# Two-layer graph attention over 8192 nodes with a guarded fast path

A Trainium2 kernel in raw Bass, and a series of changes to it. Each change is traced through the code, then its result is given.

The fast path gathers adjacency pieces by indirect DMA into six `adj_in` buffers; ScalarE turns each piece into edge bytes in `pack_bytes` and, on the layer 0 passes, sums the mask into `cnt`. VectorE transposes the bytes into a ring of five edge blocks and forms weight tiles as `max(r, rho)` times the edge, which TensorE multiplies with the folded features into PSUM. For layer 0, `scales` builds `inv` from the row sums and the joined edge counts, and `scaled` adds `hr`; layer 1 divides by the row sum and adds the residual from `x_mid`. Semaphores written by hand order the engines, and `verdict` in `path` records whether a general path has to redo the work.

## The inputs

The reference program's inputs, by name, type and shape:

~~~text
x: float32 [8192, 128]
adj: int32 [8192, 8192]
L0_gnn_W: float32 [128, 128]
L0_gnn_a: float32 [256, 1]
L1_gnn_W: float32 [128, 128]
L1_gnn_a: float32 [256, 1]
~~~

## The kernel

This version passes the check below. Parts that the changes do not touch are left out, as marked.

~~~python
from contextlib import ExitStack
import concourse.bass as bass
from concourse import mybir
ALU = mybir.AluOpType
ACT = mybir.ActivationFunctionType
AX = mybir.AxisListType
F32 = mybir.dt.float32
BF16 = mybir.dt.bfloat16
U8 = mybir.dt.uint8
U16 = mybir.dt.uint16
I32 = mybir.dt.int32
N = 8192
F = 128
P = 128
T = N // P
FZ = F + 1
HZ = F + 3
ALPHA = 0.2
THR = 1e-4
EPS = 1e-5
CH = 2048
NC = N // CH
SLOTS = 2
BP = P // 4
ADJS = 3
ACCS = 3
UJ = 8
U = T // UJ
UC = U // NC
Q = 16
QT = T // Q
QN = QT * P
XP = 8
XQ = 4
UN = 6
LEAD = 4
LOOPS = (T - LEAD) // UN
G = 8
GW = G * P
NG = T // G
BK = 4
HALVES = 2
COLS = 2
LC = N // BK // COLS
CT = T // COLS
SBT = 8
SUBS = CT // SBT
NSUB = T // SBT
PIECES = HALVES * BK * BK
ORDER = [3, 0, 1, 2, 4, 5, 6, 7]
KEPT = COLS * ORDER[0]
PASSES = list(range(NG * COLS)) + [KEPT + 1] + [COLS * g + c for g in ORDER[1:] for c in range(COLS)]
NA = 6
ER = 5
RING = 4
FOLDS = 8
CB = CH // P
HALF = 0.5
FAST_SPREAD = 85.0
SHIFT = 30.0
MARGIN = 0.01
SMALL = 1e-30
NEVER = 1e30
def kernel_program(nc, x, adj, W0, a0, W1, a1, out):
    ctx = ExitStack()
    def sb(name, shape, dt=F32):
        return ctx.enter_context(nc.sbuf_tensor(name, shape, dt))
    def ps(name, cols):
        return ctx.enter_context(nc.psum_tensor(name, [P, cols], F32))
    sems = {}
    def sem(name):
        if name not in sems:
            sems[name] = ctx.enter_context(nc.semaphore(name))
        return sems[name]
    with ctx:
        arena = sb("arena", [P, 5 * N])
        def part(start, size):
            return arena[:, start:start + size]
# ... lines 79 to 84 left out
        h_all = sb("h_all", [P, T, HZ])
        half_step = sb("half_step", [P, 1])
        piece_rows = sb("piece_rows", [P, T * BK * COLS], I32)
        ident = sb("ident", [P, P])
        ones = sb("ones", [P, P])
        one_each = sb("one_each", [P, BP])
        a_three = sb("a_three", [P, 3])
        a_threes = [a_three, sb("a_three1", [P, 3])]
        W_exts = [sb(f"W_ext{i}", [P, F + 4]) for i in range(2)]
        WT = sb("WT", [P, P])[:]
# ... lines 95 to 100 left out
        extreme_diag = sb("extreme_diag", [P, 3])
        z_sums = sb("z_sums", [P, XP])
        z_sum_all = sb("z_sum_all", [P, 1])[:]
        verdict = sb("verdict", [P, 1])
        sd_next = sb("sd_next", [P, T, 3])
        rows_of = sb("rows_of", [P, BK, P])
        cnt = [sb(f"cnt{i}", [P, BK, G, COLS]) for i in range(2)]
        quarter_counts = sb("quarter_counts", [P, BK, G])
        inv = sb("inv", [P, G])
        fl = sb("fl", [P, G])
        mean_row = sb("mean_row", [P, F])
        sd_col = sb("sd_col", [P, T, 3])
        D_col = sb("D_col", [P, T])
        rho_col = sb("rho_col", [P, T])
        r_col = sb("r_col", [P, T])
        low_exp = sb("low_exp", [P, 2])
        at_risk = sb("at_risk", [P, T])
        path = sb("path", [P, 1], I32)
        warm = sb("warm", [P, 4])
        lin = sb("lin", [P, T])
        top = sb("top", [P, 1])
        low = sb("low", [P, 1])
        base = sb("base", [P, 1])
        exp_bias = sb("exp_bias", [P, 3])
        flag = sb("flag", [P, 3])
        z_part = sb("z_part", [P, SLOTS, NC])
        cnt_part = sb("cnt_part", [P, SLOTS, NC])
        v_part = sb("v_part", [P, NC])
        v_top = sb("v_top", [P, 4])
        neg_m = sb("neg_m", [P, SLOTS])
        z_sum = sb("z_sum", [P, UN])
        n_edges = sb("n_edges", [P, UN])
        theta = sb("theta", [P, UN])
        scale = sb("scale", [P, UN])
        empty = sb("empty", [P, UN])
        x_res = rows_of[:, 0:ACCS, :]
        h_res = st[:].rearrange("p t k -> p (t k)").rearrange("p (b f) -> p b f", f=F)
# ... lines 138 to 142 left out
        def bank(i, banks=1):
            return psum[:, i * 512:(i + banks) * 512]
# ... lines 145 to 147 left out
        x_mid = nc.dram_tensor("x_mid", [N, F], F32, kind="Internal").ap()
        h_mid = nc.dram_tensor("h_mid", [N, F], F32, kind="Internal").ap()
        r_mid = nc.dram_tensor("r_mid", [1, N], F32, kind="Internal").ap()
        h1_mid = nc.dram_tensor("h1_mid", [NG - 1, P, GW], F32, kind="Internal").ap()
        d_mid = nc.dram_tensor("d_mid", [1, N], F32, kind="Internal").ap()
        edgesT = nc.dram_tensor("edgesT", [SUBS, P, SBT * GW], U8, kind="Internal").ap()
        packs = [part(h * CT * P, CT * P) for h in range(HALVES)]
        pack_bytes = [w.bitcast(U8).rearrange("p (a w k) -> p k a w", a=BK, k=BK) for w in packs]
        pack_words = [w.rearrange("p (a m j) -> p m a j", a=BK, j=BP) for w in packs]
        edges = part(2 * N, ER * SBT * GW // 4)
        edge_words = edges.rearrange("p (s b h i) -> p s h b i", s=ER, b=SBT, h=HALVES)
        edge_bytes = edges.bitcast(U8).rearrange("p (s b n k) -> p s b k n", s=ER, b=SBT, k=BK)
        edge_blocks = edges.bitcast(U8).rearrange("p (s w) -> p s w", s=ER)
        adj_in = [part(4 * N - (NA - i) * LC, LC).bitcast(I32) for i in range(NA)]
        assert 2 * N + ER * SBT * GW // 4 <= 4 * N - NA * LC
        adj_in_loaded = [sem(f"adj_in_loaded{i}") for i in range(NA)]
        masked = sem("masked")
        turned = sem("edges_turned")
# ... lines 166 to 234 left out
        TP = T // XP
        def tiles(ap):
            return ap.rearrange("p (t f) -> p t f", t=G)
        def eight_of(ap, i):
            return ap.rearrange("(g p t) f -> g p t f", g=NG, p=P)[i]
        def quarters(ap, i):
            c, t = divmod(i * TP, CT)
            four = ap.rearrange("(c b t j) f -> c b j t f", c=COLS, b=BK, j=BP)
            return [(slice(b * BP, (b + 1) * BP), four[c, b, :, t:t + TP, :]) for b in range(BK)]
        def part_of(layer, i):
            return slice(i * TP, (i + 1) * TP)
        def zT_ps(layer, i):
            return bank(2 * (i % 2) if layer == 0 else 4 * (i % 2), 2)
        def h_ps(layer, i, half):
            b = 4 + 2 * half if layer == 0 else 4 * (i % 2) + 2 * (1 - half)
            return bank(b, 2).rearrange("p (t c) -> p t c", c=256)[:, :, 0:HZ]
        def half_of(i, half):
            return slice(i * TP + half * TP // 2, i * TP + (half + 1) * TP // 2)
# ... lines 253 to 257 left out
        def acc_tile(g, k):
            b = bank(g % 2 * (G // 2) + k // 2)
            return b[:, k % 2 * 256:k % 2 * 256 + FZ]
        def sums_of(g):
            four = bank(g % 2 * (G // 2), G // 2).rearrange("p (k c) -> p k c", c=256)
            return four[:, :, F]
        def counts_at(g):
            return bank(g % 2 * (G // 2))[:, 160:160 + G]
        def r_of(layer, g):
            row = g if layer == 0 else ORDER[g]
            r = r_ps if g == 0 else r_row[:, row * GW:(row + 1) * GW]
            return r.rearrange("p (k n) -> p k n", k=BK)
        def piece(n):
            g, c = divmod(PASSES[n // PIECES], COLS)
            r = n % PIECES
            h, k, a = r // (BK * BK), r // BK % BK, r % BK
            return g, c, h, k, a
        def load_piece(pool, n):
            g, c, h, k, a = piece(n)
            if n >= NA:
                pool.wait_ge(masked, n - NA + 1)
            column = ((g * G + 2 * k + h) * BK + a) * COLS + c
            pool.indirect_dma_start(adj_in[n % NA], None, adj_pieces,
                                    bass.IndirectOffsetOnAxis(ap=piece_rows[:, column:column + 1], axis=0))\
                .then_inc(adj_in_loaded[n % NA], 16)
        def mask_piece(act, n):
            g, c, h, k, a = piece(n)
            act.wait_ge(adj_in_loaded[n % NA], 16 * (n // NA + 1))
            if n >= PIECES and k == 0 and a == 0:
                act.wait_ge(turned, turn_number(n // PIECES - 1, h, SUBS - 1))
            into = cnt[g % 2][:, a, 2 * k + h, c:c + 1] if n < NG * COLS * PIECES else None
            nc.scalar.activation(pack_bytes[h][:, k, a], adj_in[n % NA], ACT.Sign, bias=half_step[:, 0:1],
                                 accum_out=into).then_inc(masked, 1)
        def turn_number(turn, h, s):
            return turn * HALVES * SUBS + h * SUBS + s + 1
        def place(turn, s):
            return (turn if turn < NG * COLS else turn + 1) * SUBS + s
        def slot(place):
            return place % ER
        def turn_edges(dve, turn, h, s):
            at = place(turn, s)
            if s == 0:
                dve.wait_ge(masked, turn * PIECES + (h + 1) * BK * BK)
            if at // SUBS in (KEPT + 1, KEPT + 2):
                dve.wait_ge(edges_stored, 16 * SUBS)
            nc.vector.transpose(edge_words[:, slot(at), h],
                                pack_words[h][:, s * SBT:(s + 1) * SBT])\
                .then_inc(turned, 1)
        def pool_fast(pool):
            steps = [0]
            def step(ins):
                steps[0] += 1
                ins.then_inc(index_made, 1)
                pool.wait_ge(index_made, steps[0])
# ... lines 312 to 332 left out
        def load_x(eng, i, which):
            for q, block in quarters(x, i)[2 * which:2 * which + 2]:
                eng.dma_start(x_all[q, part_of(0, i), :], block).then_inc(x_loaded[i], 16)
        def sync_fast(sp):
            def load_weights(layer, W_in, a_in):
                sp.dma_start(W_exts[layer][:, 0:F], W_in).then_inc(w_loaded[layer], 16)
                sp.dma_start(a_threes[layer][:, 0:1], a_in[0:F, :]).then_inc(w_loaded[layer], 16)
                sp.dma_start(a_threes[layer][:, 1:2], a_in[F:2 * F, :]).then_inc(w_loaded[layer], 16)
            def store_kept(s):
                sp.wait_ge(turned, turn_number(KEPT, HALVES - 1, s))
                sp.dma_start(edgesT[s], edge_blocks[:, slot(place(KEPT, s))]).then_inc(edges_stored, 16)
            def load_kept(s):
                at = NG * NSUB + s
                sp.wait_ge(formed, (at - ER + 1) * SBT)
                sp.dma_start(edge_blocks[:, slot(at)], edgesT[s]).then_inc(edges_loaded, 16)
            def store_x(g):
                sp.wait_ge(out_ready, g + 1)
                sp.dma_start(eight_of(x_mid, g), tiles(ye)).then_inc(x_stored, 16)
            def load_xr(g):
                if g >= 1:
                    sp.wait_ge(z_turned[1], g)
                for q, block in quarters(x, g):
                    sp.dma_start(tiles(xr)[q], block).then_inc(xr_loaded, 16)
            def store_h1(i):
                sp.wait_ge(h_kept[1], 2 * (i + 1))
                sp.dma_start(h1_mid[i], ye).then_inc(h1_stored, 16)
            def store_r(layer):
                sp.wait_ge(rows_ready, layer + 1)
                sp.dma_start(r_mid.rearrange("o (t p) -> (o t) p", p=P), r_rows[0:T, :]).then_inc(r_stored, 16)
                sp.wait_ge(r_stored, 16 * (layer + 1))
            def load_r(i, c):
                sp.dma_start(r_row[:, c], r_mid[:, c].partition_broadcast(P)).then_inc(r_loaded[i], 16)
# ... lines 365 to 381 left out
            def store_out(g):
                sp.wait_ge(acc_read, NG + g + 1)
                for q, block in quarters(out, ORDER[g]):
                    sp.dma_start(block, tiles(xo)[q]).then_inc(out_stored, 16)
            def load_residual(g):
                if g >= 1:
                    sp.wait_ge(acc_read, NG + g)
                sp.dma_start(tiles(xr), eight_of(x_mid, ORDER[g])).then_inc(res_loaded, 16)
# ... lines 390 to 395 left out
            for i in range(NG - 1):
                sp.dma_start(h_all[:, part_of(1, i), 0:F], h1_mid[i].rearrange("p (t f) -> p t f", f=F))\
                    .then_inc(h1_loaded, 16)
            store_x(NG - 1)
            store_r(1)
            load_r(2, slice(0, N))
            sp.wait_ge(x_stored, 16 * NG)
            sp.wait_ge(z_turned[1], NG)
            for g in range(NG):
                load_residual(g)
                if g >= 1:
                    store_out(g - 1)
            store_out(NG - 1)
            sp.wait_ge(out_stored, 16 * BK * NG)
        def scalar_fast(act):
            def deviation(layer, no, c):
                act.wait_ge(var_ready[layer], no + 1)
                nc.scalar.activation(std[:, c], var[:, c], ACT.Sqrt).then_inc(std_ready[layer], 1)
            def warm_up(i, function):
                nc.scalar.activation(warm[:, i:i + 1], ones[:, 0:1], function)
            def keep_first_zT(i):
                act.wait_ge(z_turned[0], i + 1)
                if i >= 2:
                    act.wait_ge(h_done[0], 2 * (i - 1))
                nc.scalar.activation(zTs[i % 2], zT_ps(0, i), ACT.Relu).then_inc(zT_ready[0], 1)
            def keep_zT(i):
                act.wait_ge(z_turned[1], i + 1)
                nc.scalar.activation(yy, zT_ps(1, i), ACT.Relu, accum_out=z_sums[:, i:i + 1])\
                    .then_inc(zT_ready[1], 1)
            def keep_h(i):
                if i < NG - 1:
                    act.wait_ge(x_stored, 16 * (i + 1))
                for half in range(2):
                    act.wait_ge(h_done[1], 2 * i + half + 1)
                    ps = h_ps(1, i, half)
                    nc.scalar.activation(sd_next[:, half_of(i, half), :], ps[:, :, F:F + 3], ACT.Identity)\
                        .then_inc(sd_kept, 1)
                    into = tiles(ye)[:, half * TP // 2:(half + 1) * TP // 2, :] if i < NG - 1 \
                        else h_all[:, half_of(i, half), 0:F]
                    nc.scalar.activation(into, ps[:, :, 0:F], ACT.Identity).then_inc(h_kept[1], 1)
            def elu(g):
                act.wait_ge(acc_read, g + 1)
                if g >= 1:
                    act.wait_ge(h1_stored, 16 * g)
                nc.scalar.activation(ye, yy, ACT.Relu, scale=-1.0).then_inc(y_neg_ready, 1)
                act.wait_ge(y_neg_ready, g + 1)
                nc.scalar.activation(ye, ye, ACT.Exp, scale=-1.0).then_inc(y_exp_ready, 1)
            def make_hr(g):
                act.wait_ge(h_folded, g + 1)
                if g >= 1:
                    act.wait_ge(acc_read, g)
                for t in range(G):
                    b = g * G + t
                    last = nc.scalar.activation(tiles(hr)[:, t, :], h_all[:, b, 0:F], ACT.Identity,
                                                scale=D_inv[:, b:b + 1])
                last.then_inc(hr_ready, 1)
            def exps(layer):
                d = sds[layer][:, :, 1]
                act.wait_ge(lin_ready, layer + 1)
                nc.scalar.activation(r_col[:], lin[:], ACT.Exp, scale=ALPHA - 1.0).then_inc(r_ready, 1)
                nc.scalar.activation(D_col[:], d, ACT.Exp, scale=ALPHA, bias=exp_bias[:, 0:1])
                nc.scalar.activation(rho_col[:], d, ACT.Exp, scale=1.0 - ALPHA, bias=exp_bias[:, 1:2])\
                    .then_inc(exps_ready, 1)
                if layer == 0:
                    nc.scalar.activation(D_inv[:], d, ACT.Exp, scale=-ALPHA, bias=exp_bias[:, 2:3])
                    nc.scalar.activation(low_exp[:, 0:1], low[:], ACT.Exp, scale=ALPHA, bias=exp_bias[:, 0:1])
                    nc.scalar.activation(low_exp[:, 1:2], low[:], ACT.Exp, scale=1.0 - ALPHA, bias=exp_bias[:, 1:2])
            zT_at = {3: 0, 4: 1, 7: 2, 8: 3}
            for i in range(XP):
                load_x(act, i, 1)
            act.wait_ge(set_up, 1)
            warm_up(0, ACT.Sqrt)
            deviation(0, 0, slice(0, T // 2))
            for i in range(PIECES):
                if i == 6:
                    deviation(0, 1, slice(T // 2, T))
                    warm_up(1, ACT.Exp)
                if i in zT_at:
                    keep_first_zT(zT_at[i])
                if i == PIECES - 2:
                    exps(0)
                mask_piece(act, i)
            for s in range(1, NG * COLS + 1):
                for i in range(PIECES):
                    if s % COLS == 0 and i == 8:
                        make_hr(s // COLS - 1)
                    if s % COLS == 0 and s >= 4 and i == 18:
                        deviation(1, s // COLS - 2, part_of(1, s // COLS - 2))
                    if s % COLS == 0 and s >= 4 and i == 29:
                        keep_zT(s // COLS - 2)
                    mask_piece(act, s * PIECES + i)
                    if s % COLS == 0 and s >= 4 and i == PIECES - 1:
                        keep_h(s // COLS - 2)
                    if s % COLS == 1 and s >= 3 and i == BK * BK:
                        elu((s - 3) // COLS)
            elu(NG - 1)
            warm_up(2, ACT.Sqrt)
            deviation(1, NG - 1, part_of(1, NG - 1))
            warm_up(3, ACT.Exp)
            keep_zT(NG - 1)
            keep_h(NG - 1)
            exps(1)
            for n in range((NG * COLS + 1) * PIECES, len(PASSES) * PIECES):
                mask_piece(act, n)
        def tensor_fast(pe):
            def join_counts(g):
                pe.wait_ge(quartered, g + 1)
                for a in range(BK):
                    last = nc.tensor.matmul(counts_at(g), rows_of[:, a, :], quarter_counts[:, a, :],
                                            start=False, stop=(a == BK - 1), skip_group_check=True)
                last.then_inc(counted, 1)
            def turn_W(layer):
                pe.wait_ge(w_loaded[layer], 48)
                if layer == 1:
                    pe.wait_ge(WT_ready, 1)
                nc.tensor.transpose(bank(6)[:, 0:P], W_exts[layer][:, 0:F], ident[:]).then_inc(W_turned, 1)
            def join_Wa(layer):
                pe.wait_ge(WT_ready, layer + 1)
                if layer == 1:
                    pe.wait_ge(W_ext_ready, 1)
                nc.tensor.matmul(bank(7)[:, 0:3], WT, a_threes[layer][:], start=True, stop=True).then_inc(Wa_done, 1)
# ... lines 517 to 535 left out
            def spread(layer):
                pe.wait_ge(extremes_ready, layer + 1)
                nc.tensor.transpose(spread_ps[0:3, 0:P], extremes, ident[:]).then_inc(extremes_turned, 1)
                pe.wait_ge(extreme_ready, layer + 1)
                nc.tensor.matmul(spread_ps[:, P:P + 3], ones[0:3, :], extreme_diag[0:3, :], start=True, stop=True)\
                    .then_inc(extreme_spread, 1)
                pe.wait_ge(diag_ready, layer + 1)
                for i in range(2):
                    c = slice(i * 512, (i + 1) * 512)
                    last = nc.tensor.matmul(r_ps[:, c], ones[:], r_diag[:, c], start=True, stop=True)
                last.then_inc(r_spread, 1)
                nc.tensor.transpose(rT_ps[0:T, 0:P], r_col[:], ident[:]).then_inc(r_turned, 1)
            def sum_tiles(layer, g):
                for j in range(T):
# ... lines 550 to 567 left out
                    elif g == 0 and j == 8:
# ... lines 569 to 571 left out
                        pe.wait_ge(risk_ready, 1)
                        nc.tensor.matmul(risk_ps[:, 0:1], ones[:], flag[:, 0:1], start=True, stop=True)\
                            .then_inc(risk_spread, 1)
            pe.wait_ge(ident_made, 2)
# ... lines 576 to 594 left out
        def vector_fast(dve):
            def link(ins):
                links[0] += 1
                ins.then_inc(chain, 1)
                dve.wait_ge(chain, links[0])
            def keep_WT(layer):
                dve.wait_ge(W_turned, layer + 1)
                nc.vector.tensor_copy(WT, bank(6)[:, 0:P]).then_inc(WT_ready, 1)
                dve.wait_ge(Wa_done, layer + 1)
                nc.vector.tensor_copy(W_exts[layer][:, F:F + 3], bank(7)[:, 0:3]).then_inc(W_ext_ready, 1)
            def statistics(source, i):
                for t in range(TP):
                    last = nc.vector.bn_stats(st[:, i * TP + t, :], source[:, t, :])
                return last
            def variance(layer, c):
                nc.vector.tensor_tensor(mean[:, c], st[:, c, 1], st[:, c, 4], ALU.add)
                nc.vector.tensor_tensor(tmp[:, c], st[:, c, 1], st[:, c, 4], ALU.subtract)
                link(nc.vector.tensor_tensor(var[:, c], st[:, c, 2], st[:, c, 5], ALU.add))
                nc.vector.tensor_scalar(mean[:, c], mean[:, c], 0.5, None, ALU.mult)
                link(nc.vector.tensor_tensor(tmp[:, c], tmp[:, c], tmp[:, c], ALU.mult))
                link(nc.vector.scalar_tensor_tensor(var[:, c], tmp[:, c], F / 4.0, var[:, c], ALU.mult, ALU.add))
# ... lines 616 to 631 left out
            def x_part(i):
                return x_all[:, part_of(0, i), :]
            def first_statistics(i):
                dve.wait_ge(x_loaded[i], 16 * BK)
                return statistics(x_part(i), i)
            def keep_zT(i):
                dve.wait_ge(z_turned[0], i + 1)
                if i >= 2:
                    dve.wait_ge(h_done[0], 2 * (i - 1))
                nc.vector.tensor_scalar(zTs[i % 2], zT_ps(0, i), 0.0, None, ALU.max).then_inc(zT_ready[0], 1)
            def keep_h(i):
                for half in range(2):
                    dve.wait_ge(h_done[0], 2 * i + half + 1)
                    nc.vector.tensor_copy(h_all[:, half_of(i, half), :], h_ps(0, i, half)).then_inc(h_kept[0], 1)
            def extreme_values(layer):
# ... lines 647 to 651 left out
                else:
                    dve.wait_ge(sd_kept, 2 * NG)
                nc.vector.tensor_reduce(extremes[:, 0:1], d, AX.X, ALU.max)
                if layer == 0:
                    nc.vector.tensor_scalar(invalid[:], sd[:, :, 2], 0.0, None, ALU.is_equal)
                else:
                    nc.vector.tensor_scalar(invalid[:], d, 0.0, None, ALU.mult)
                link(nc.vector.tensor_reduce(extremes[:, 1:2], d, AX.X, ALU.min))
                nc.vector.tensor_scalar(extremes[:, 1:2], extremes[:, 1:2], -1.0, None, ALU.mult)
                nc.vector.tensor_reduce(extremes[:, 2:3], invalid[:], AX.X, ALU.max).then_inc(extremes_ready, 1)
                dve.wait_ge(extremes_turned, layer + 1)
                link(nc.vector.tensor_reduce(extreme[0:3, :], spread_ps[0:3, 0:P], AX.X, ALU.max))
                nc.vector.tensor_scalar(extreme_diag[0:3, :], ident[0:3, 0:3], extreme[0:3, 0:1], None, ALU.mult)\
                    .then_inc(extreme_ready, 1)
                dve.wait_ge(extreme_spread, layer + 1)
                nc.vector.tensor_copy(top[:], spread_ps[:, P:P + 1])
                nc.vector.tensor_copy(flag[:, 1:2], spread_ps[:, P + 2:P + 3])
                link(nc.vector.tensor_scalar(low[:], spread_ps[:, P + 1:P + 2], -1.0, None, ALU.mult))
                nc.vector.tensor_scalar(exp_bias[:, 0:1], top[:], -ALPHA, SHIFT, ALU.mult, ALU.add)
                nc.vector.tensor_scalar(exp_bias[:, 1:2], top[:], ALPHA - 1.0, None, ALU.mult)
                if layer == 0:
                    nc.vector.tensor_scalar(exp_bias[:, 2:3], top[:], ALPHA, -SHIFT, ALU.mult, ALU.add)
                nc.vector.tensor_scalar(lin[:], sd[:, :, 0], top[:, 0:1], 0.0, ALU.add, ALU.max)\
                    .then_inc(lin_ready, 1)
            def diagonals(layer):
# ... lines 677 to 682 left out
            def keep_rows(layer):
                dve.wait_ge(r_turned, layer + 1)
                if layer == 1:
                    dve.wait_ge(r_stored, 16)
                nc.vector.tensor_copy(r_rows[0:T, :], rT_ps[0:T, 0:P]).then_inc(rows_ready, 1)
            def judge(layer):
                link(nc.vector.tensor_tensor(flag[:, 2:3], top[:], low[:], ALU.subtract))
                link(nc.vector.tensor_scalar(flag[:, 2:3], flag[:, 2:3], FAST_SPREAD, None, ALU.is_gt))
                if layer == 0:
                    link(nc.vector.tensor_tensor(verdict[:], flag[:, 2:3], flag[:, 1:2], ALU.max))
                else:
                    link(nc.vector.tensor_tensor(flag[:, 2:3], flag[:, 2:3], flag[:, 1:2], ALU.max))
                    link(nc.vector.tensor_tensor(verdict[:], verdict[:], flag[:, 2:3], ALU.max))
                    dve.wait_ge(risk_spread, 1)
                    link(nc.vector.tensor_scalar(flag[:, 1:2], risk_ps[:, 0:1], 0.0, None, ALU.is_gt))
                    link(nc.vector.tensor_tensor(verdict[:], verdict[:], flag[:, 1:2], ALU.max))
                    nc.vector.tensor_copy(path[:], verdict[:])
            def fold(layer, i):
                D = D_col[:].rearrange("p (t o) -> p t o", o=1)
                if i == 0:
                    nc.vector.tensor_copy(h_all[:, :, F:FZ], D)
                c = slice(i * T // FOLDS, (i + 1) * T // FOLDS)
                nc.vector.tensor_tensor(h_all[:, c, 0:F], h_all[:, c, 0:F], D[:, c].to_broadcast([P, T // FOLDS, F]),
                                        ALU.mult).then_inc(h_folded, 1)
            def scales(g):
                mine = slice(g * G, (g + 1) * G)
                nc.vector.tensor_scalar(fl[:], r_col[:, mine], low_exp[:, 1:2], low_exp[:, 0:1], ALU.max, ALU.mult)
                dve.wait_ge(summed, (g + 1) * T)
                link(nc.vector.tensor_scalar(inv[:], sums_of(g), SMALL, 1.0 / HALF, ALU.max, ALU.mult))
                nc.vector.scalar_tensor_tensor(at_risk[:, mine], sums_of(g), THR * 1.001, fl[:], ALU.mult, ALU.is_gt)
                link(nc.vector.reciprocal(inv[:], inv[:]))
                dve.wait_ge(counted, g + 1)
                link(nc.vector.scalar_tensor_tensor(inv[:], counts_at(g), float(N), inv[:], ALU.add, ALU.mult))
                dve.wait_ge(hr_ready, g + 1)
                if g >= 1:
                    dve.wait_ge(h_done[1], 2 * g)
            def scaled(g, k):
                cols = slice(k * F, (k + 1) * F)
                return nc.vector.scalar_tensor_tensor(yy[:, cols], acc_tile(g, k)[:, 0:F], inv[:, k:k + 1],
                                                      hr[:, cols], ALU.mult, ALU.add)
            def finish_0(g, step):
                if step == 0:
                    scales(g)
                elif step == 1:
                    for k in range(G // 2):
                        scaled(g, k)
                elif step == 2:
                    for k in range(G // 2, G):
                        last = scaled(g, k)
                    last.then_inc(acc_read, 1)
                elif step == 3:
                    dve.wait_ge(y_exp_ready, g + 1)
                    link(nc.vector.scalar_tensor_tensor(ye, ye, -1.0, yy, ALU.add, ALU.max))
                elif step == 4:
                    dve.wait_ge(xr_loaded, 16 * BK * (g + 1))
# ... lines 738 to 748 left out
            def finish_1(g):
                dve.wait_ge(summed, (NG + g + 1) * T)
                nc.vector.tensor_scalar(fl[:], sums_of(g), 0.0, None, ALU.is_le)
                link(nc.vector.tensor_scalar(inv[:], sums_of(g), SMALL, None, ALU.max))
                link(nc.vector.reciprocal(inv[:], inv[:]))
                dve.wait_ge(res_loaded, (g + 1) * 16)
                for k in range(G):
# ... lines 756 to 761 left out
                for k in range(G):
                    cols = slice(k * F, (k + 1) * F)
                    last = nc.vector.scalar_tensor_tensor(xo[:, cols], acc_tile(g, k)[:, 0:F], inv[:, k:k + 1],
                                                          xr[:, cols], ALU.mult, ALU.add)
                last.then_inc(acc_read, 1)
            def form_tiles(layer, g, between):
                for j in range(T):
# ... lines 769 to 777 left out
                    nc.vector.scalar_tensor_tensor(wTs[m % RING].rearrange("p (k n) -> p k n", k=BK), r_of(layer, g),
                                                   rho_col[:, j:j + 1], edge_bytes[:, slot(m // SBT), j % SBT],
                                                   ALU.max, ALU.mult).then_inc(formed, 1)
                    between(j)
            def fold_next(layer, g, j):
                if g == 0 and j % (T // FOLDS) == 0 and j < T - T // FOLDS:
                    fold(layer, j // (T // FOLDS) + 1)
            def turn_next(layer, g, j):
                chunk = (layer * NG + g) * COLS + j // CT + 1
                turn = chunk if layer == 0 else chunk - 1
                if j % CT in turn_at and chunk != NG * COLS and turn < len(PASSES):
                    h, s = turn_at[j % CT]
                    at = place(turn, s)
                    if at >= ER:
                        dve.wait_ge(formed, (at - ER + 1) * SBT)
                    turn_edges(dve, turn, h, s)
            turn_at = {15: (0, 0), 17: (0, 1), 19: (0, 2), 24: (0, 3), 25: (1, 0), 27: (1, 1), 29: (1, 2), 31: (1, 3)}
            turn_late = {1: (1, 1), 3: (1, 2), 5: (1, 3)}
            finish_at = {5: 0, 7: 1, 9: 2, 34: 3, 36: 4, 37: 5, 44: 6, 45: 7, 46: 8}
            nc.vector.memset(half_step[:], -HALF)
            nc.vector.memset(a_threes[0][:, 2:3], 1.0)
            nc.vector.memset(a_threes[1][:, 2:3], 1.0)
            nc.vector.memset(ones[:], 1.0).then_inc(set_up, 1)
            link(nc.vector.memset(rows_of[:], 0.0))
            dve.wait_ge(ident_made, 2)
            link(nc.vector.tensor_reduce(one_each[:], ident[:].rearrange("p (b i) -> p i b", b=BK), AX.X, ALU.add))
            for a in range(BK):
                nc.vector.tensor_copy(rows_of[:, a, a * BP:(a + 1) * BP], one_each[:])
            keep_WT(0)
            for i in range(XP // 2):
                last = first_statistics(i)
            link(last)
            variance(0, slice(0, T // 2))
            first_statistics(4)
            inverse(0, 0, slice(0, T // 2))
            normalise(0, 0, x_part(0), x_part(0))
            normalise(0, 1, x_part(1), x_part(1))
            keep_WT(1)
# ... lines 816 to 873 left out
            for g in range(NG):
                if g == 1:
                    dve.wait_ge(r_loaded[2], 16)
                def between(j):
# ... lines 878 to 880 left out
                    if g == 0 and j == 2:
                        nc.vector.tensor_reduce(flag[:, 0:1], at_risk[:], AX.X, ALU.max).then_inc(risk_ready, 1)
                        link(nc.vector.tensor_reduce(z_sum_all, z_sums[:], AX.X, ALU.add))
                        nc.vector.tensor_scalar(mean_cols, ones[:], z_sum_all, 1.0 / N, ALU.mult, ALU.mult)\
                            .then_inc(mean_ready, 1)
                    if g == 0 and j == 12:
# ... lines 887 to 897 left out
                def _(sp):
                    sync_fast(sp)
                @block.scalar
                def _(act):
                    scalar_fast(act)
                @block.tensor
                def _(pe):
                    tensor_fast(pe)
                @block.vector
                def _(dve):
                    vector_fast(dve)
                @block.gpsimd
                def _(pool):
                    pool_fast(pool)
        def general_prepare(layer, x_in, W_in, a_in):
# ... lines 913 to 924 left out
            WT = part(at, P)
# ... lines 926 to 943 left out
            def wait(eng, sm, per_layer, value):
                eng.wait_ge(sm, layer * per_layer + value)
# ... lines 946 to 970 left out
            TQ = T // XQ
# ... lines 972 to 988 left out
            def vector_rows(dve):
                links = [0]
                def link(ins):
                    links[0] += 1
                    ins.then_inc(chain, 1)
                    dve.wait_ge(chain, links[0])
                def variance(i):
# ... lines 996 to 1002 left out
                    link(nc.vector.tensor_tensor(var[:, c], st[:, c, 2], st[:, c, 5], ALU.add))
                    nc.vector.tensor_scalar(mean[:, c], mean[:, c], 0.5, None, ALU.mult)
                    link(nc.vector.tensor_tensor(tmp[:, c], tmp[:, c], tmp[:, c], ALU.mult))
                    link(nc.vector.scalar_tensor_tensor(var[:, c], tmp[:, c], F / 4.0, var[:, c],
# ... lines 1007 to 1017 left out
                def normalise(q):
                    for t in range(q * QT, (q + 1) * QT):
                        last = nc.vector.tensor_scalar(hn[:, t, :], x_all[:, t, :], mean[:, t:t + 1],
                                                       rstd[:, t:t + 1], ALU.subtract, ALU.mult)
                    last.then_inc(hn_ready, 1)
# ... lines 1023 to 1034 left out
                d = sd_col[:, :, 1]
                nc.vector.tensor_reduce(extremes[:, 0:1], d, AX.X, ALU.max)
                if first:
                    nc.vector.tensor_scalar(invalid, sd_col[:, :, 2], 0.0, None, ALU.is_equal)
                else:
                    nc.vector.tensor_scalar(invalid, d, 0.0, None, ALU.mult)
                link(nc.vector.tensor_reduce(extremes[:, 1:2], d, AX.X, ALU.min))
                nc.vector.tensor_scalar(extremes[:, 1:2], extremes[:, 1:2], -1.0, None, ALU.mult)
                nc.vector.tensor_reduce(extremes[:, 2:3], invalid, AX.X, ALU.max).then_inc(extremes_ready, 1)
                nc.vector.scalar_tensor_tensor(d_valid, invalid, -NEVER, d, ALU.mult, ALU.add)\
                    .then_inc(d_valid_ready, 1)
                wait(dve, extremes_turned, 1, 1)
                link(nc.vector.tensor_reduce(extreme[0:3, :], ps_a[0:3, 0:P], AX.X, ALU.max))
                nc.vector.tensor_scalar(extreme_diag[0:3, :], ident[0:3, 0:3], extreme[0:3, 0:1], None, ALU.mult)\
                    .then_inc(extreme_ready, 1)
# ... lines 1050 to 1062 left out
            def scalar_rows(act):
                def deviation(i):
                    c = slice(i * TQ, (i + 1) * TQ)
                    wait(act, var_ready, XQ, i + 1)
                    nc.scalar.activation(std[:, c], var[:, c], ACT.Sqrt).then_inc(std_ready, 1)
                def keep(q):
                    tiles = slice(q * QT, (q + 1) * QT)
# ... lines 1070 to 1121 left out
            def pool_rows(pool):
                pass
            return sync_rows, scalar_rows, tensor_rows, vector_rows, pool_rows
        def general_path(layer, x_in, x_to):
# ... lines 1126 to 1129 left out
            LK = 2 * NC
# ... lines 1131 to 1152 left out
            SHIFT_LINKS = 4
            TILE_LINKS = SHIFT_LINKS + (3 if first else 1)
            FINISH_LINKS = 3
            RES = 32 if first else 16
# ... lines 1157 to 1160 left out
            def chunk(c):
                return slice(c * CH, (c + 1) * CH)
# ... lines 1163 to 1170 left out
            def wait(eng, sm, it, per_step, value):
                if value > 0:
                    eng.wait_ge(sm, it * (UN * per_step) + value)
            def runs(st, lag):
                return 0 <= st - lag < T
            def wait_adj(eng, it, st, i):
                no = st * LK + i
                eng.wait_ge(adj_loaded[no % ADJS], it * (UN * LK // ADJS * 16) + (no // ADJS + 1) * 16)
            def wait_slot(eng, it, st, c):
                wait(eng, turned, it, U, (st - SLOTS) * U + (c + 1) * UC if st >= SLOTS else 0)
            def wait_moved(eng, it, st, u):
                if u < 0:
                    st, u = st - 1, u + U
                wait(eng, by_act, it, U, (st - 1) * U + u + 1 if st >= 1 else 0)
# ... lines 1185 to 1208 left out
            def scalar_rows(act):
                def move_unit(it, st, u):
                    if runs(st, 1):
                        wait(act, turned, it, U, (st - 1) * U + u + 1)
                        wait(act, summed, it, U, (st - 1) * U + u - 1)
                        nc.scalar.activation(wT[u % 2], turn[u % 2], ACT.Identity)\
                            .then_inc(by_act, 1)
                def step(it, st):
                    for c in range(NC):
                        for u in range(c * UC, (c + 1) * UC):
                            move_unit(it, st, u)
                        if first and c == 1 and runs(st, 2):
                            wait(act, acc_read, it, 1, st - 1)
                            wait(act, rest_link, it, 2, (st - 3) * 2 + 1)
                            nc.scalar.activation(y_exp[:], y[:], ACT.Relu, scale=-1.0).then_inc(y_neg_ready, 1)
                            wait(act, y_neg_ready, it, 1, st - 1)
                            nc.scalar.activation(y_exp[:], y_exp[:], ACT.Exp, scale=-1.0).then_inc(y_exp_ready, 1)
                    if runs(st, 0):
                        wait(act, m_ready, it, 1, st + 1)
# ... lines 1228 to 1266 left out
            def vector_rows(dve):
                def link(ins, sm, it, per_step, value):
                    ins.then_inc(sm, 1)
                    wait(dve, sm, it, per_step, value)
                def tlink(ins, it, st, i):
                    link(ins, tile_link, it, TILE_LINKS, st * TILE_LINKS + i)
                def flink(ins, it, st, i):
                    link(ins, finish_link, it, FINISH_LINKS, (st - 2) * FINISH_LINKS + i)
                def probe(it, st, c):
# ... lines 1276 to 1280 left out
                    wait(dve, adj_used, it, LK, st * LK + c + 1)
                    nc.vector.tensor_reduce(v_part[:, c:c + 1], w, AX.X, ALU.max).then_inc(probe_link, 1)
                    wait(dve, probe_link, it, NC, st * NC + c + 1)
                    nc.vector.tensor_scalar(w, w, 0.0, None, ALU.is_gt, ALU.add,
# ... lines 1285 to 1296 left out
                def lrelu(it, st, c):
# ... lines 1298 to 1300 left out
                    wait(dve, lrelu_link, it, NC, st * NC + c + 1)
                    nc.vector.scalar_tensor_tensor(w, w, ALPHA, w, ALU.mult, ALU.max).then_inc(lrelu_done, 1)
                def mask(it, st, c):
                    w = weights[st % SLOTS][:, chunk(c)]
# ... lines 1305 to 1321 left out
                def threshold(it, st, c):
                    w = weights[st % SLOTS][:, chunk(c)]
                    nc.vector.scalar_tensor_tensor(w, w, theta[:, st % UN:st % UN + 1], w, ALU.is_ge, ALU.mult)\
                        .then_inc(thresholded, 1)
# ... lines 1326 to 1378 left out
                dve.wait_ge(d_loaded, 16)
                nc.vector.tensor_scalar(row2, d_row, base[:, 0:1], 0.0, ALU.subtract, ALU.max).then_inc(row_link, 1)
                dve.wait_ge(row_link, 1)
                steps(dve, step)
            def pool_rows(pool):
                pass
            return sync_rows, scalar_rows, tensor_rows, vector_rows, pool_rows
        def wait_in(eng, sm, it, per_group, value):
            if value > 0:
                eng.wait_ge(sm, it * (2 * per_group) + value)
# ... lines 1389 to 1418 left out
                def _(sp):
                    if_flagged(sp, 0)
                @block.scalar
                def _(act):
                    if_flagged(act, 1)
                @block.tensor
                def _(pe):
                    if_flagged(pe, 2)
                @block.vector
                def _(dve):
                    if_flagged(dve, 3)
                @block.gpsimd
                def _(pool):
                    if_flagged(pool, 4)
        fast_program()
        general_program()
_INS = ['x', 'adj', 'L0_gnn_W', 'L0_gnn_a', 'L1_gnn_W', 'L1_gnn_a']
_OUTS = [((8192, 128), 'float32')]
def kernel(**inputs):
# ... lines 1438 to 1443 left out
    for name in _INS:
        a = _np.ascontiguousarray(inputs[name])
        arrays[f"in_{name}_dram"] = a
        args.append(nc.dram_tensor(f"in_{name}_dram", a.shape, _mybir.dt.from_np(a.dtype), kind="ExternalInput").ap())
    for i, (shape, dtype) in enumerate(_OUTS):
        dt = _mybir.dt.from_np(_np.dtype(dtype))
        args.append(nc.dram_tensor(f"out_{i}_dram", shape, dt, kind="ExternalOutput").ap())
# ... lines 1451 to 1455 left out
~~~

## The check

Each version is built for the chip and then run in the instruction-level simulator with its race detector on. The run must end, and the outputs must be finite and agree with the reference within bounds. A version can fail by a data race (a PSUM bank conflict among them), a semaphore race, a deadlock, NaN or inf, wrong values, a read of memory that it has not written, or a refusal by the build. The simulator fills memory that was never written with NaN and refuses most reads of bytes that still belong to an earlier tile.

## Change 1, to the kernel above

~~~diff
--- before.py
+++ after.py
@@ -55,7 +55,7 @@
 RING = 4
 FOLDS = 8
 CB = CH // P
-HALF = 0.5
+STEEP = 200.0
 FAST_SPREAD = 85.0
 SHIFT = 30.0
 MARGIN = 0.01
@@ -286,7 +286,7 @@
             if n >= PIECES and k == 0 and a == 0:
                 act.wait_ge(turned, turn_number(n // PIECES - 1, h, SUBS - 1))
             into = cnt[g % 2][:, a, 2 * k + h, c:c + 1] if n < NG * COLS * PIECES else None
-            nc.scalar.activation(pack_bytes[h][:, k, a], adj_in[n % NA], ACT.Sign, bias=half_step[:, 0:1],
+            nc.scalar.activation(pack_bytes[h][:, k, a], adj_in[n % NA], ACT.Sigmoid, bias=half_step[:, 0:1], scale=STEEP,
                                  accum_out=into).then_inc(masked, 1)
         def turn_number(turn, h, s):
             return turn * HALVES * SUBS + h * SUBS + s + 1
@@ -411,8 +411,6 @@
             def deviation(layer, no, c):
                 act.wait_ge(var_ready[layer], no + 1)
                 nc.scalar.activation(std[:, c], var[:, c], ACT.Sqrt).then_inc(std_ready[layer], 1)
-            def warm_up(i, function):
-                nc.scalar.activation(warm[:, i:i + 1], ones[:, 0:1], function)
             def keep_first_zT(i):
                 act.wait_ge(z_turned[0], i + 1)
                 if i >= 2:
@@ -464,12 +462,10 @@
             for i in range(XP):
                 load_x(act, i, 1)
             act.wait_ge(set_up, 1)
-            warm_up(0, ACT.Sqrt)
             deviation(0, 0, slice(0, T // 2))
             for i in range(PIECES):
                 if i == 6:
                     deviation(0, 1, slice(T // 2, T))
-                    warm_up(1, ACT.Exp)
                 if i in zT_at:
                     keep_first_zT(zT_at[i])
                 if i == PIECES - 2:
@@ -489,9 +485,7 @@
                     if s % COLS == 1 and s >= 3 and i == BK * BK:
                         elu((s - 3) // COLS)
             elu(NG - 1)
-            warm_up(2, ACT.Sqrt)
             deviation(1, NG - 1, part_of(1, NG - 1))
-            warm_up(3, ACT.Exp)
             keep_zT(NG - 1)
             keep_h(NG - 1)
             exps(1)
@@ -708,11 +702,11 @@
                 mine = slice(g * G, (g + 1) * G)
                 nc.vector.tensor_scalar(fl[:], r_col[:, mine], low_exp[:, 1:2], low_exp[:, 0:1], ALU.max, ALU.mult)
                 dve.wait_ge(summed, (g + 1) * T)
-                link(nc.vector.tensor_scalar(inv[:], sums_of(g), SMALL, 1.0 / HALF, ALU.max, ALU.mult))
+                link(nc.vector.tensor_scalar(inv[:], sums_of(g), SMALL, None, ALU.max))
                 nc.vector.scalar_tensor_tensor(at_risk[:, mine], sums_of(g), THR * 1.001, fl[:], ALU.mult, ALU.is_gt)
                 link(nc.vector.reciprocal(inv[:], inv[:]))
                 dve.wait_ge(counted, g + 1)
-                link(nc.vector.scalar_tensor_tensor(inv[:], counts_at(g), float(N), inv[:], ALU.add, ALU.mult))
+                link(nc.vector.tensor_tensor(inv[:], inv[:], counts_at(g), ALU.mult))
                 dve.wait_ge(hr_ready, g + 1)
                 if g >= 1:
                     dve.wait_ge(h_done[1], 2 * g)
@@ -794,7 +788,7 @@
             turn_at = {15: (0, 0), 17: (0, 1), 19: (0, 2), 24: (0, 3), 25: (1, 0), 27: (1, 1), 29: (1, 2), 31: (1, 3)}
             turn_late = {1: (1, 1), 3: (1, 2), 5: (1, 3)}
             finish_at = {5: 0, 7: 1, 9: 2, 34: 3, 36: 4, 37: 5, 44: 6, 45: 7, 46: 8}
-            nc.vector.memset(half_step[:], -HALF)
+            nc.vector.memset(half_step[:], -STEEP / 2)
             nc.vector.memset(a_threes[0][:, 2:3], 1.0)
             nc.vector.memset(a_threes[1][:, 2:3], 1.0)
             nc.vector.memset(ones[:], 1.0).then_inc(set_up, 1)
~~~

The mask becomes a `Sigmoid` with scale `STEEP` and bias `-STEEP / 2`, `scales` multiplies the plain reciprocal by `counts_at(g)` alone, and the `warm_up` calls go. Two things are to be checked: whether `pack_bytes` receives exactly one for an edge and zero otherwise, and whether the `accum_out` sums in `cnt` bring the plain edge count to `counts_at(g)`.

`adj_in` holds integers, and `half_step` now holds `-STEEP / 2` = -100. An entry of 1 becomes 200 - 100 = 100 and an entry of 0 becomes -100. `Sigmoid` of 100 differs from one by about e^-100, below fp32 resolution; of -100 it is about 4e-44. As U8 these are 1 and 0, the factors that `form_tiles` needs in `edge_bytes`. The memset of `half_step` stays ahead of the one on `ones` that raises `set_up`, for which ScalarE waits.

The same values go to `accum_out`. Two column pieces of `LC` = 1024 entries and four partitions joined by `rows_of` cover 8192 entries, so `counts_at(g)` is E plus less than 1e-39. `inv` is 1/sum after the reciprocal, and the `tensor_tensor`, with one PSUM input and after the wait on `counted`, makes it E/sum. `at_risk` reads `sums_of(g)` itself.

The `warm_up` activations carried no `then_inc` and wrote only `warm`, which no printed instruction reads. Both printed uses of `HALF` go with its definition.

Verdict: it passes the check.

Result: the version passed the check.

## Change 2, on top of change 1

~~~diff
--- before.py
+++ after.py
@@ -116,7 +116,6 @@
         low_exp = sb("low_exp", [P, 2])
         at_risk = sb("at_risk", [P, T])
         path = sb("path", [P, 1], I32)
-        warm = sb("warm", [P, 4])
         lin = sb("lin", [P, T])
         top = sb("top", [P, 1])
         low = sb("low", [P, 1])
@@ -286,7 +285,7 @@
             if n >= PIECES and k == 0 and a == 0:
                 act.wait_ge(turned, turn_number(n // PIECES - 1, h, SUBS - 1))
             into = cnt[g % 2][:, a, 2 * k + h, c:c + 1] if n < NG * COLS * PIECES else None
-            nc.scalar.activation(pack_bytes[h][:, k, a], adj_in[n % NA], ACT.Sigmoid, bias=half_step[:, 0:1], scale=STEEP,
+            nc.scalar.activation(pack_bytes[h][:, k, a], adj_in[n % NA], ACT.Sign, bias=half_step[:, 0:1], scale=STEEP,
                                  accum_out=into).then_inc(masked, 1)
         def turn_number(turn, h, s):
             return turn * HALVES * SUBS + h * SUBS + s + 1
@@ -702,11 +701,11 @@
                 mine = slice(g * G, (g + 1) * G)
                 nc.vector.tensor_scalar(fl[:], r_col[:, mine], low_exp[:, 1:2], low_exp[:, 0:1], ALU.max, ALU.mult)
                 dve.wait_ge(summed, (g + 1) * T)
-                link(nc.vector.tensor_scalar(inv[:], sums_of(g), SMALL, None, ALU.max))
+                link(nc.vector.tensor_scalar(inv[:], sums_of(g), SMALL, 2.0, ALU.max, ALU.mult))
                 nc.vector.scalar_tensor_tensor(at_risk[:, mine], sums_of(g), THR * 1.001, fl[:], ALU.mult, ALU.is_gt)
                 link(nc.vector.reciprocal(inv[:], inv[:]))
                 dve.wait_ge(counted, g + 1)
-                link(nc.vector.tensor_tensor(inv[:], inv[:], counts_at(g), ALU.mult))
+                link(nc.vector.scalar_tensor_tensor(inv[:], counts_at(g), float(N), inv[:], ALU.add, ALU.mult))
                 dve.wait_ge(hr_ready, g + 1)
                 if g >= 1:
                     dve.wait_ge(h_done[1], 2 * g)
~~~

The mask function becomes `Sign` with scale `STEEP`, `scales` doubles the clamped sum and adds `float(N)` to `counts_at(g)`, and the `warm` buffer is deleted. Two things are to be checked: whether the doubled sum and the added `float(N)` match what `Sign` accumulates into `cnt`, and whether no remaining instruction refers to `warm`.

`half_step` holds `-STEEP / 2` = -100 and the scale is 200, so an edge reaches `Sign` as 100 and an absent edge as -100. `Sign` depends only on the sign, so it returns +1 and -1, the two values that the kernel above sends to `pack_bytes` from inputs of 0.5 and -0.5. The stored bytes are therefore the same.

`accum_out` adds these values over 8192 entries per row: `LC` = 1024, two column pieces, four partitions joined by `rows_of`. With E edges the total is E - (8192 - E) = 2E - 8192. Adding `float(N)` gives 2E. The `tensor_scalar` first clamps, then multiplies by 2.0, so the reciprocal is 1/(2 sum) and the product is E/sum. `at_risk` still takes `sums_of(g)` unscaled from PSUM, and the read of `counts_at(g)` still follows the wait on `counted`.

In the printed code `warm` was named only by its allocation and by the body of `warm_up`. The version it starts from has neither that function nor its calls, so the deleted buffer has no user.

Verdict: it passes the check.

Result: the version passed the check.

## Change 3, to the kernel above

~~~diff
--- before.py
+++ after.py
@@ -489,9 +489,7 @@
                     if s % COLS == 1 and s >= 3 and i == BK * BK:
                         elu((s - 3) // COLS)
             elu(NG - 1)
-            warm_up(2, ACT.Sqrt)
             deviation(1, NG - 1, part_of(1, NG - 1))
-            warm_up(3, ACT.Exp)
             keep_zT(NG - 1)
             keep_h(NG - 1)
             exps(1)
~~~

Two `warm_up` activations, one `Sqrt` and one `Exp`, are removed from the tail of `scalar_fast`, around the last `deviation` call. Two things are to be checked: whether the `Sqrt` in `deviation` and the `Exp` in `exps` compute correctly without a preceding warm-up, and whether no later instruction or semaphore wait depends on the writes to `warm[:, 2:4]`.

`deviation(1, NG - 1, part_of(1, NG - 1))` waits for `var_ready[1]` to reach 8, reads `var[:, c]` and writes `std[:, c]`. `exps(1)` waits for `lin_ready` to reach 2 and reads `lin`, `d` and `exp_bias`. Neither takes an operand from a warm-up. What a warm-up could leave behind is the active function table. The Trainium skill ("ScalarE: Activation LUTs") states that a pass of the compiler back end puts a table load before every activation that needs one. The `Sqrt` and the three `Exp` calls of layer 1 thus get their tables in any case; only the moment of the load moves.

`warm_up` writes `warm[:, i:i + 1]` and reads `ones[:, 0:1]`. Columns 2 and 3 are an input of no printed instruction. The call has no `then_inc`, so no semaphore count changes: `std_ready[1]` still gets seven increments in the loop and the eighth from this `deviation`. `keep_zT(NG - 1)` keeps its own wait for `z_turned[1]` at 8, and `keep_h` waits on `h_done[1]`.

Verdict: it passes the check.

Result: the version passed the check.

## Change 4, on top of change 2

~~~diff
--- before.py
+++ after.py
@@ -285,7 +285,7 @@
             if n >= PIECES and k == 0 and a == 0:
                 act.wait_ge(turned, turn_number(n // PIECES - 1, h, SUBS - 1))
             into = cnt[g % 2][:, a, 2 * k + h, c:c + 1] if n < NG * COLS * PIECES else None
-            nc.scalar.activation(pack_bytes[h][:, k, a], adj_in[n % NA], ACT.Sign, bias=half_step[:, 0:1], scale=STEEP,
+            nc.scalar.activation(pack_bytes[h][:, k, a], adj_in[n % NA], ACT.Sigmoid, bias=half_step[:, 0:1], scale=STEEP,
                                  accum_out=into).then_inc(masked, 1)
         def turn_number(turn, h, s):
             return turn * HALVES * SUBS + h * SUBS + s + 1
~~~

The mask activation in `mask_piece` becomes `Sigmoid` in place of `Sign`, with the same `half_step` bias and `STEEP` scale, and `scales` stays as it is. Two things are to be checked: whether `pack_bytes` holds one for each edge and zero elsewhere, and whether `counts_at(g)` plus `float(N)`, over the doubled sum, equals edges divided by the row's sum.

The input to the function is 200 times the entry plus `half_step`, which holds -100. An edge gives `Sigmoid` of 100, which is one in fp32, and an absent edge gives `Sigmoid` of -100, about 4e-44. As U8 these are 1 and 0. `pack_bytes` is right, and so are the weight tiles and `sums_of(g)`.

The accumulator takes the same values, one and almost zero. Over the 8192 entries of a row (1024 per piece, two column pieces, four partitions) `counts_at(g)` becomes E, the plain number of edges; no -1 is added for the absent ones. `scales` still doubles the clamped sum and adds `float(N)`, so `inv` becomes (E + 8192) / (2 sum).

That equals E/sum only when E is 8192, a row joined to every node. A row with 64 edges gets 8256/128 = 64.5 times the wanted factor. `scaled` applies it to each `acc_tile(g, k)` of layer 0. `at_risk` reads the sums and not `inv`, so that test does not see the error, and the wrong `yy` goes on.

Verdict: it gives wrong values.

Result: the version gave wrong values.

~~~text
output 0 (8192, 128): relative error 1.186e+02 (under 2e-2 is asked for); farthest at (5586, 2): 9989.109375 for 68.07686614990234
~~~

## Change 5, on top of change 1

~~~diff
--- before.py
+++ after.py
@@ -116,7 +116,6 @@
         low_exp = sb("low_exp", [P, 2])
         at_risk = sb("at_risk", [P, T])
         path = sb("path", [P, 1], I32)
-        warm = sb("warm", [P, 4])
         lin = sb("lin", [P, T])
         top = sb("top", [P, 1])
         low = sb("low", [P, 1])
@@ -286,7 +285,7 @@
             if n >= PIECES and k == 0 and a == 0:
                 act.wait_ge(turned, turn_number(n // PIECES - 1, h, SUBS - 1))
             into = cnt[g % 2][:, a, 2 * k + h, c:c + 1] if n < NG * COLS * PIECES else None
-            nc.scalar.activation(pack_bytes[h][:, k, a], adj_in[n % NA], ACT.Sigmoid, bias=half_step[:, 0:1], scale=STEEP,
+            nc.scalar.activation(pack_bytes[h][:, k, a], adj_in[n % NA], ACT.Sign, bias=half_step[:, 0:1], scale=STEEP,
                                  accum_out=into).then_inc(masked, 1)
         def turn_number(turn, h, s):
             return turn * HALVES * SUBS + h * SUBS + s + 1
~~~

The mask activation becomes `Sign` in place of `Sigmoid`, with the same `half_step` bias and `STEEP` scale, and the `warm` buffer is deleted, while `scales` stays as it is. Two things are to be checked: whether `counts_at(g)`, which multiplies `inv` directly, holds the plain edge count of each row, and whether no remaining instruction refers to `warm`.

With scale 200 and `half_step` at -100, an edge reaches `Sign` as 100 and an absent edge as -100, so the results are +1 and -1. `accum_out` sums them into `cnt`, and `join_counts` adds the four partitions of a row through `rows_of`. Over 8192 entries (1024 per piece, two column pieces, four partitions) a row with E edges gives E - (8192 - E) = 2E - 8192.

`scales` still multiplies by `counts_at(g)` directly: the `tensor_tensor` turns 1/sum into (2E - 8192)/sum. Nothing there adds `float(N)` or halves the value. It equals E/sum only for E = 8192. A row with 64 edges gets -8064 where 64 is wanted, a factor of -126, wrong in size and in sign. `scaled` puts that on every `acc_tile(g, k)` of layer 0, so `yy` is wrong, and `at_risk`, which reads the sums and not `inv`, does not see it.

`warm` was named by its allocation and by `warm_up`. The version it starts from holds neither the function nor a call, so deleting the buffer is harmless.

Verdict: it gives wrong values.

Result: the version gave wrong values.

~~~text
output 0 (8192, 128): relative error 2.366e+02 (under 2e-2 is asked for); farthest at (2896, 29): 24716.525390625 for 0.5012550354003906
~~~
